# A change to a kernel

A Trainium2 kernel in Tile for eight cores. Each change is traced through the code before it is run; then its result is given, and at the end why.

## The inputs

From the reference program:

~~~python
kernel_name = 'mk_sandwich_d1_jaxref_r8_494994'
~~~

The reference program's inputs, by name, type and shape, before any split over the cores:

~~~text
L0_attn_x: bfloat16 [4, 1024, 128]
L0_attn_w_down_q: bfloat16 [64, 128]
L0_attn_w_down_kv: bfloat16 [64, 128]
L0_attn_w_up_q: bfloat16 [1024, 64]
L0_attn_w_up_k: bfloat16 [1024, 64]
L0_attn_w_up_v: bfloat16 [1024, 64]
L0_attn_w_out: bfloat16 [128, 1024]
L0_attn_ln_scale: bfloat16 [128]
L0_attn_ln_bias: bfloat16 [128]
L0_ffn_router_kernel_DE: bfloat16 [128, 8]
L0_ffn_kernel_gating_EDF: bfloat16 [8, 128, 256]
L0_ffn_kernel_up_EDF: bfloat16 [8, 128, 256]
L0_ffn_kernel_down_EFD: bfloat16 [8, 256, 128]
~~~

## The kernel

This version passes the check below. Lines that stand in the diff are not repeated here, as marked.

~~~python
# ... lines 1 to 14 stand in the diff
    inv = 1.0 / 10000.0 ** (np.arange(0, 64, 2, dtype=np.float32) / 64)
    fr = np.outer(np.arange(1024, dtype=np.float32), inv)
    cos = np.concatenate([np.cos(fr), np.cos(fr)], -1)[:, ::2].T
# ... lines 18 to 24 stand in the diff
            for two in range(2):
                row = h * 64 + 2 * i + two
# ... lines 27 to 33 stand in the diff
    out = outs[0]
    rope_np, cst_np = _tables()
    rope_d = nc.inline_tensor(rope_np, name="rope_tab")
    cst_d = nc.inline_tensor(cst_np, name="cst_tab")
    x_d = ins[pre + "x"]
    import contextlib
    st = contextlib.ExitStack()
    with st:
        cp = st.enter_context(tc.tile_pool(name="const", bufs=1))
# ... lines 43 to 325 stand in the diff
~~~

## The check

Each version is built for the chip and then run in the instruction-level simulator with its race detector on. The run must end, and the outputs must be finite and agree with the reference within bounds. A version can fail by a data race, a semaphore race, a deadlock, NaN or inf, wrong values, a read of memory that it has not written, or a refusal by the build. The simulator fills memory that was never written with NaN and refuses most reads of bytes that still belong to an earlier tile. Tile gives a tile its slot at its first write; tiles of one tag take their slots in the order in which the code first writes them, while other ready work may be reordered; a deadlock over slots is found when the kernel is built.

## Change 1, to the kernel above

~~~diff
--- before.py
+++ after.py
@@ -1,14 +1,15 @@
 import numpy as np
 from concourse import bass, mybir
 dt = mybir.dt
-F16, BF, F32, I32 = dt.float16, dt.bfloat16, dt.float32, dt.int32
+F16, BF, F32 = dt.float16, dt.bfloat16, dt.float32
 ACT = mybir.ActivationFunctionType
 ALU = mybir.AluOpType
-AX = mybir.AxisListType
 PSUM = bass.MemoryType.PSUM
 EPS = 1e-5
-NP_ = 8
-CHUNKS = [(0, 256), (256, 128), (384, 128)]
+NJ = 4
+OWN_POS = [0, 1, 5, 7]
+PAR_POS = [2, 3, 4, 6]
+SEGS = [(256, 256), (0, 128), (128, 128), (512, 256), (768, 128), (896, 128)]
 def input_shard_spec():
     return {"L0_attn_x": (("core_a", "core_b"), None, None)}
 def _tables():
@@ -18,7 +19,14 @@
     sin = np.concatenate([np.sin(fr), np.sin(fr)], -1)[:, ::2].T
     C = np.concatenate([cos, cos, cos, cos], 0)
     S = np.concatenate([-sin, sin, -sin, sin], 0)
-    rope = np.stack([C, S], 1).reshape(128, 2, 2, 512).transpose(2, 0, 1, 3)
+    tab = np.stack([C, S], 1)
+    rope = np.zeros((2, 128, 2, 1024), np.float32)
+    for half in range(2):
+        for t in range(4):
+            own = half * 512 + 4 * np.arange(128) + t
+            par = (1 - half) * 512 + 4 * np.arange(128) + t
+            rope[half, :, :, OWN_POS[t] * 128 : OWN_POS[t] * 128 + 128] = tab[:, :, own]
+            rope[half, :, :, PAR_POS[t] * 128 : PAR_POS[t] * 128 + 128] = tab[:, :, par]
     perm = np.zeros((128, 256), np.float32)
     for h in range(2):
         for i in range(32):
@@ -27,7 +35,7 @@
                 perm[row, h * 64 + two * 32 + i] = 1
                 perm[row, 128 + h * 64 + (1 - two) * 32 + i] = 1
     cst = np.concatenate([np.eye(128, dtype=np.float32), perm], 1)
-    return np.ascontiguousarray(rope).astype(np.float16), cst.astype(np.float16)
+    return rope.astype(np.float16), cst.astype(np.float16)
 def kernel(tc, ins, outs):
     nc = tc.nc
     pre = "L0_attn_"
@@ -43,283 +51,405 @@
         wp = st.enter_context(tc.tile_pool(name="work", bufs=3))
         pS = st.enter_context(tc.tile_pool(name="pS", bufs=2, space=PSUM))
         pO = st.enter_context(tc.tile_pool(name="pO", bufs=1, space=PSUM))
-        pM = st.enter_context(tc.tile_pool(name="pM", bufs=3, space=PSUM))
+        pM = st.enter_context(tc.tile_pool(name="pM", bufs=2, space=PSUM))
+        pY = st.enter_context(tc.tile_pool(name="pY", bufs=1, space=PSUM))
+        snd01 = cp.tile([128, 2, 128], F16, name="snd01")
+        snd2 = cp.tile([128, 1, 128], F16, name="snd2")
+        snd3 = cp.tile([128, 1, 128], F16, name="snd3")
+        rcv01 = cp.tile([128, 8, 256], F16, name="rcv01")
+        rcv2 = cp.tile([128, 8, 128], F16, name="rcv2")
+        rcv3 = cp.tile([128, 8, 128], F16, name="rcv3")
+        mine = cp.tile([128, 4, 128], BF, name="mine")
+        every = [cp.tile([128, 8, 128], BF, name=f"every{t}") for t in range(4)]
+        cc = st.enter_context(
+            tc.collective(
+                replica_groups=[list(range(8))],
+                shared_outs=[rcv01[:], rcv2[:], rcv3[:]] + [e[:] for e in every],
+                sems=7,
+            )
+        )
+        st.enter_context(tc.manual_schedule())
         def mm(o, l, r, start=True, stop=True, **kw):
             return nc.tensor.matmul(o, l, r, start=start, stop=stop, **kw)
-        def bank(dtype=F32, name="m"):
-            return pM.tile([128, 512 if dtype == F32 else 1024], dtype, name=name, tag="m")
+        def bank(tag="m", dtype=F32):
+            n = 512 if dtype == F32 else 1024
+            if tag == "m":
+                return pM.tile([128, n], dtype, name="bm", tag="m")
+            return pY.tile([128, n], dtype, name="by", tag="y")
         pid = nc.sync.partition_id()
         half = nc.sync.snap(pid & 1)
+        ppid = nc.gpsimd.partition_id()
+        ph = nc.gpsimd.snap(1 - (ppid & 1))
+        pr = nc.s_assert_within(ppid >> 1, 0, 3)
         x_sb = cp.tile([128, 8, 128], BF, name="x_sb")
         cst = cp.tile([128, 384], F16, name="cst")
-        rope = cp.tile([128, 2, 2, 512], F16, name="rope")
-        x3 = x_d[0, :, :].rearrange("(g t p) d -> g p t d", g=2, p=128)
-        nc.sync.dma_start(out=x_sb[:, 0:4, :], in_=x3[bass.ds(half, 1)].squeeze(0) if False else x_d[0, bass.ds(half * 512, 512), :].rearrange("(t p) d -> p t d", p=128))
+        rope = cp.tile([128, 2, 1024], F16, name="rope")
+        xo = x_d[0, bass.ds(half * 512, 512), :].rearrange("(p t) d -> p t d", t=4)
+        xp = x_d[0, bass.ds((1 - half) * 512, 512), :].rearrange("(p t) d -> p t d", t=4)
+        nc.sync.dma_start(out=x_sb[:, 0:2, :], in_=xo[:, 0:2, :])
+        nc.sync.dma_start(out=x_sb[:, 2:4, :], in_=xp[:, 0:2, :])
         wdn = cp.tile([128, 128], BF, name="wdn")
+        nc.scalar.dma_start(out=cst[:], in_=cst_d[:, :])
         nc.scalar.dma_start(out=wdn[0:64, :], in_=ins[pre + "w_down_q"][:, :])
         nc.scalar.dma_start(out=wdn[64:128, :], in_=ins[pre + "w_down_kv"][:, :])
-        nc.scalar.dma_start(out=cst[:], in_=cst_d[:, :])
         sb2 = cp.tile([128, 2], BF, name="sb2")
-        nc.scalar.dma_start(out=sb2[:, 0:1], in_=ins[pre + "ln_scale"][:].unsqueeze(1))
-        nc.scalar.dma_start(out=sb2[:, 1:2], in_=ins[pre + "ln_bias"][:].unsqueeze(1))
-        nc.sync.dma_start(out=x_sb[:, 4:8, :], in_=x_d[0, bass.ds((1 - half) * 512, 512), :].rearrange("(t p) d -> p t d", p=128))
-        wqk = cp.tile([128, 8, 128], BF, name="wqk")
-        nc.scalar.dma_start(out=wqk[:, :, 0:64], in_=ins[pre + "w_up_q"][:, :].rearrange("(t p) c -> p t c", p=128))
-        nc.scalar.dma_start(out=wqk[:, :, 64:128], in_=ins[pre + "w_up_k"][:, :].rearrange("(t p) c -> p t c", p=128))
-        nc.sync.dma_start(out=rope[:, 0, :, :], in_=rope_d[bass.ds(half, 1), :, :, :].rearrange("o p a b -> p (o a) b"))
-        nc.sync.dma_start(out=rope[:, 1, :, :], in_=rope_d[bass.ds(1 - half, 1), :, :, :].rearrange("o p a b -> p (o a) b"))
-        wo = cp.tile([128, 1024], BF, name="wo")
-        nc.gpsimd.dma_start(out=wo[:], in_=ins[pre + "w_out"][:, :])
-        wv = cp.tile([128, 8, 128], BF, name="wv")
+        nc.gpsimd.dma_start(out=sb2[:, 0:1], in_=ins[pre + "ln_scale"][:].unsqueeze(1))
+        nc.gpsimd.dma_start(out=sb2[:, 1:2], in_=ins[pre + "ln_bias"][:].unsqueeze(1))
+        wqk = cp.tile([128, 4, 128], BF, name="wqk")
+        nc.sync.dma_start(out=wqk[:, :, 0:64], in_=ins[pre + "w_up_q"][bass.ds(half * 512, 512), :].rearrange("(t p) c -> p t c", p=128))
+        nc.sync.dma_start(out=wqk[:, :, 64:128], in_=ins[pre + "w_up_k"][bass.ds(half * 512, 512), :].rearrange("(t p) c -> p t c", p=128))
+        nc.sync.dma_start(out=x_sb[:, 4::2, :], in_=xp[:, 2:4, :])
+        nc.sync.dma_start(out=x_sb[:, 5::2, :], in_=xo[:, 2:4, :])
+        for a in range(2):
+            nc.sync.dma_start(
+                out=rope[:, :, 512 * a : 512 * a + 512],
+                in_=rope_d[bass.ds(half, 1), :, :, 512 * a : 512 * a + 512].rearrange("o p a b -> p (o a) b"),
+            )
+        cka = cp.tile([128, 8, 65], F16, name="cka")
+        nc.gpsimd.memset(cka[:, :, 64:65], 1.0)
+        wv = cp.tile([128, 4, 128], BF, name="wv")
         nc.gpsimd.memset(wv[:], 0.0)
-        wv_d = ins[pre + "w_up_v"][:, :].rearrange("(t h p) c -> h p t c", h=2, p=64)
-        nc.gpsimd.dma_start(out=wv[0:64, :, 0:64], in_=wv_d[0])
-        nc.gpsimd.dma_start(out=wv[64:128, :, 64:128], in_=wv_d[1])
-        wr = cp.tile([128, 8], BF, name="wr")
-        nc.gpsimd.dma_start(out=wr[:], in_=ins["L0_ffn_router_kernel_DE"][:, :])
-        wg = cp.tile([128, 8, 256], BF, name="wg")
-        wu = cp.tile([128, 8, 256], BF, name="wu")
-        wdw = cp.tile([128, 8, 2, 128], BF, name="wdw")
-        nc.gpsimd.dma_start(out=wg[:], in_=ins["L0_ffn_kernel_gating_EDF"][:, :, :].rearrange("e d f -> d e f"))
-        nc.gpsimd.dma_start(out=wu[:], in_=ins["L0_ffn_kernel_up_EDF"][:, :, :].rearrange("e d f -> d e f"))
-        nc.gpsimd.dma_start(out=wdw[:], in_=ins["L0_ffn_kernel_down_EFD"][:, :, :].rearrange("e (a p) d -> p e a d", p=128))
+        nhalf = cp.tile([128, 4], F32, name="nhalf")
+        nc.gpsimd.memset(nhalf[:], -0.5)
         ident = cst[:, 0:128]
         perm = cst[:, 128:384]
-        def rsqrt(o, v, n, mul, add):
-            a = wp.tile([128, n], F32, name="rs_a")
-            t = wp.tile([128, n], F32, name="rs_t")
-            nc.vector.tensor_scalar(a[:], v, mul, add, ALU.mult, ALU.add)
-            nc.vector.tensor_scalar(t[:].bitcast(I32), a[:].bitcast(I32), 1, None, ALU.logical_shift_right)
-            nc.vector.tensor_scalar(o.bitcast(I32), t[:].bitcast(I32), -1.0, float(0x5F3759DF), ALU.mult, ALU.add)
-            for _ in range(3):
-                nc.vector.tensor_mul(t[:], o, o)
-                nc.vector.scalar_tensor_tensor(t[:], t[:], -0.5, a[:], ALU.mult, ALU.mult)
-                nc.vector.scalar_tensor_tensor(o, t[:], 1.5, o, ALU.add, ALU.mult)
-        def stats(src, n, name):
-            bs = wp.tile([128, n, 6], F32, name=name + "_bs")
-            mv = wp.tile([128, n, 2], F32, name=name + "_mv")
-            for i in range(n):
-                nc.vector.bn_stats(bs[:, i, :], src(i))
-                nc.vector.bn_aggr(mv[:, i, :], bs[:, i, :])
-            return mv
-        mvx = cp.tile([128, 8, 2], F32, name="mvx")
-        rh = cp.tile([128, 8], F32, name="rh")
-        ry = cp.tile([128, 4], F32, name="ry")
-        xn = cp.tile([128, 8, 128], F16, name="xn")
-        xnT = cp.tile([128, 1024], F16, name="xnT")
-        y_sb = cp.tile([128, 4, 128], F32, name="y_sb")
         wdT = cp.tile([128, 128], F16, name="wdT")
         sbf = cp.tile([128, 2], F32, name="sbf")
         bet = cp.tile([128, 1], F32, name="bet")
         nc.vector.tensor_copy(sbf[:], sb2[:])
-        ps = bank()
+        ps = bank("y")
         mm(ps[:, 0:128], wdn[:], ident)
         wdTu = cp.tile([128, 128], BF, name="wdTu")
         nc.scalar.copy(wdTu[:], ps[:, 0:128])
-        nc.vector.tensor_scalar(wdT[:], ps[:, 0:128], sbf[:, 0:1], None, ALU.mult)
-        ps = bank()
-        mm(ps[:, 0:1], wdTu[:], sb2[:, 1:2])
-        nc.vector.tensor_copy(bet[:], ps[:, 0:1])
+        nc.vector.tensor_scalar(wdT[:], ps[:, 0:128], sbf[:, 0:1], float((1.0 + EPS) ** -0.5), ALU.mult, ALU.mult)
+        mm(ps[:, 256:257], wdTu[:], sb2[:, 1:2])
+        nc.vector.tensor_copy(bet[:], ps[:, 256:257])
+        bsx = cp.tile([128, 8, 6], F32, name="bsx")
+        mvx = cp.tile([128, 8, 2], F32, name="mvx")
+        rh = cp.tile([128, 8], F32, name="rh")
+        ry = cp.tile([128, 8], F32, name="ry")
+        xn = cp.tile([128, 8, 128], F16, name="xn")
+        xnT = cp.tile([128, 1024], F16, name="xnT")
         cT = cp.tile([128, 1024], F16, name="cT")
-        cka = cp.tile([128, 8, 65], F16, name="cka")
-        nc.gpsimd.memset(cka[:, :, 64:65], 1.0)
-        bsx = cp.tile([128, 8, 6], F32, name="bsx")
-        for g in range(2):
+        wT = cp.tile([128, 4, 256], BF, name="wT")
+        def g_stats(g):
             for i in range(4 * g, 4 * g + 4):
                 nc.vector.bn_stats(bsx[:, i, :], x_sb[:, i, :])
+            for i in range(4 * g, 4 * g + 4):
                 nc.vector.bn_aggr(mvx[:, i, :], bsx[:, i, :])
-            rsqrt(rh[:, 4 * g : 4 * g + 4], mvx[:, 4 * g : 4 * g + 4, 1], 4, 1.0 + EPS, EPS * EPS)
-            pt = bank(F16)
+            s = slice(4 * g, 4 * g + 4)
+            nc.vector.tensor_scalar(rh[:, s], mvx[:, s, 1], float(EPS * EPS / (1.0 + EPS)), None, ALU.add)
+            nc.gpsimd.tensor_tensor(rh[:, s], rh[:, s], nhalf[:, 0:4], ALU.pow)
+        def g_norm(g):
+            pt = bank("m", F16)
             for i in range(4 * g, 4 * g + 4):
                 nc.vector.tensor_scalar(xn[:, i, :], x_sb[:, i, :], mvx[:, i, 0:1], rh[:, i : i + 1], ALU.subtract, ALU.mult)
                 nc.tensor.transpose(pt[:, (i % 4) * 128 : (i % 4) * 128 + 128], xn[:, i, :], ident)
+            nc.scalar.copy(xnT[:, 512 * g : 512 * g + 512], pt[:, 0:512])
+        def g_lat(g):
             sl = slice(512 * g, 512 * g + 512)
-            nc.scalar.copy(xnT[:, sl], pt[:, 0:512])
-            pc = bank()
+            pc = bank("y")
             mm(pc[:], wdT[:], xnT[:, sl])
-            nc.vector.tensor_scalar(cT[:, sl], pc[:], bet[:, 0:1], None, ALU.add)
-            pt = bank(F16)
+            nc.scalar.activation(cT[:, sl], pc[:], ACT.Identity, bias=bet[:, 0:1])
+        def g_cka(g):
+            pt = bank("y", F16)
             for i in range(4):
-                nc.tensor.transpose(pt[:, i * 128 : i * 128 + 128], cT[:, 512 * g + i * 128 : 512 * g + i * 128 + 128], ident)
-            nc.scalar.copy(cka[:, 4 * g : 4 * g + 4, 0:64], pt[:, 0:512].rearrange("p (t c) -> p t c", t=4)[:, :, 64:128])
-        wT = cp.tile([128, 8, 256], BF, name="wT")
-        for j2 in range(4):
-            ps = bank()
+                c0 = 512 * g + i * 128
+                nc.tensor.transpose(pt[:, i * 128 : i * 128 + 128], cT[:, c0 : c0 + 128], ident)
+            nc.vector.tensor_copy(cka[:, 4 * g : 4 * g + 4, 0:64], pt[:, 0:512].rearrange("p (t c) -> p t c", t=4)[:, :, 64:128])
+        kT = [cp.tile([128, 1024], F16, name=f"kT{j}") for j in range(NJ)]
+        qT = [cp.tile([128, 1024], F16, name=f"qT{j}") for j in range(NJ)]
+        ntag = [0]
+        def unit(j, isk, u, eng=None, tags=("m", "m", "y")):
+            lo = 64 if isk else 0
+            cs = slice(256 * u, 256 * u + 256)
+            p = bank(tags[ntag[0] % len(tags)])
+            ntag[0] += 1
+            for s in range(2):
+                mm(p[:, 256 * s : 256 * s + 256], wT[lo : lo + 64, j, 128 * s : 128 * s + 128], cT[lo : lo + 64, cs])
+            t = wp.tile([128, 2, 256], F16, name="rp", bufs=4)
+            nc.vector.tensor_mul(t[:], p[:].rearrange("p (s c) -> p s c", s=2), rope[:, :, cs])
+            (eng or nc.gpsimd).tensor_add((kT if isk else qT)[j][:, cs], t[:, 0, :], t[:, 1, :])
+        rl_all = cp.tile([128, 8, 8], F32, name="rl_all")
+        blocks = []
+        for si, (q0, C) in enumerate(SEGS):
+            for j in range(NJ):
+                nb = 4 if C == 256 else 2
+                for b in range(nb):
+                    blocks.append((si, q0, C, j, b, nb))
+        Sb, Pb, Ob, Onb = {}, {}, {}, {}
+        def QK(i):
+            if i >= len(blocks):
+                return
+            si, q0, C, j, b, nb = blocks[i]
+            S = Sb[i] = pS.tile([128, 2, 512], F32, name="S")
+            nk = 512 // C
+            for kk in range(nk):
+                kt = b * nk + kk
+                for h in range(2):
+                    r = slice(64 * h, 64 * h + 64)
+                    mm(S[:, h, kk * C : kk * C + C], kT[j][r, kt * 128 : kt * 128 + 128], qT[j][r, q0 : q0 + C])
+        def EXP(i):
+            P = Pb[i] = wp.tile([128, 2, 512], BF, name="P")
+            nc.scalar.activation(P[:], Sb.pop(i)[:], ACT.Exp, scale=0.125)
+        def PV(i):
+            si, q0, C, j, b, nb = blocks[i]
+            nk, nq = 512 // C, C // 128
+            P = Pb.pop(i)
+            if b == 0:
+                Ob[0] = pO.tile([128, 512], F32, name="O")
+            Ov = Ob[0][:, 0 : 2 * nq * 66].rearrange("p (h t c) -> p h t c", h=2, t=nq)
+            for kk in range(nk):
+                kt = b * nk + kk
+                for h in range(2):
+                    for t in range(nq):
+                        mm(
+                            Ov[:, h, t, 0:65],
+                            P[:, h, kk * C + t * 128 : kk * C + t * 128 + 128],
+                            cka[:, kt, :],
+                            start=(kt == 0 and h == 0 and t == 0),
+                            stop=(kt == 7 and h == 1 and t == nq - 1),
+                            skip_group_check=True,
+                        )
+            if b == nb - 1:
+                if j == 0:
+                    Onb[si] = wp.tile([128, nq, 512], F16, name="On", bufs=3)
+                On = Onb[si]
+                t0 = q0 // 128
+                rl = rl_all[:, t0 : t0 + nq, 2 * j : 2 * j + 2].rearrange("p t h -> p h t")
+                nc.vector.reciprocal(rl, Ov[:, :, :, 64])
+                for h in range(2):
+                    nc.vector.tensor_tensor(
+                        On[:, :, j * 128 + h * 64 : j * 128 + h * 64 + 64],
+                        Ov[:, h, :, 0:64],
+                        rl[:, h, :].unsqueeze(2).to_broadcast([128, nq, 64]),
+                        ALU.mult,
+                    )
+        wo = cp.tile([128, 512], BF, name="wo")
+        M = cp.tile([128, 4, 128], F16, name="M")
+        wr = cp.tile([128, 8], BF, name="wr")
+        wg = cp.tile([128, 8, 256], BF, name="wg")
+        wu = cp.tile([128, 8, 256], BF, name="wu")
+        wdw = cp.tile([128, 8, 2, 128], BF, name="wdw")
+        def late_loads():
+            for t in (wo[0:1, 0:1], wr[0:1, 0:1], wg[0:1, 0, 0:1], wu[0:1, 0, 0:1], wdw[0:1, 0, 0, 0:1]):
+                nc.vector.tensor_copy(t, cT[0:1, 1023:1024])
+            nc.sync.dma_start(out=wo[:], in_=ins[pre + "w_out"][:, bass.ds(half * 512, 512)])
+            wv_d = ins[pre + "w_up_v"][bass.ds(half * 512, 512), :].rearrange("(t h p) c -> h p t c", h=2, p=64)
+            nc.sync.dma_start(out=wv[0:64, :, 0:64], in_=wv_d[0])
+            nc.sync.dma_start(out=wv[64:128, :, 64:128], in_=wv_d[1])
+            nc.sync.dma_start(out=wr[:], in_=ins["L0_ffn_router_kernel_DE"][:, :])
+            nc.sync.dma_start(out=wg[:], in_=ins["L0_ffn_kernel_gating_EDF"][:, :, :].rearrange("e d f -> d e f"))
+            nc.sync.dma_start(out=wu[:], in_=ins["L0_ffn_kernel_up_EDF"][:, :, :].rearrange("e d f -> d e f"))
+            nc.sync.dma_start(out=wdw[:], in_=ins["L0_ffn_kernel_down_EFD"][:, :, :].rearrange("e (a p) d -> p e a d", p=128))
+        y_sb = cp.tile([128, 4, 128], F32, name="y_sb")
+        def build_M():
+            for t in range(4):
+                i = OWN_POS[t]
+                nc.gpsimd.tensor_scalar(ry[:, t : t + 1], mvx[:, i, 1:2], EPS, None, ALU.add)
+            nc.gpsimd.tensor_tensor(ry[:, 0:4], ry[:, 0:4], nhalf[:, 0:4], ALU.pow)
+            woT = cp.tile([128, 4, 128], BF, name="woT")
+            ps = bank("m")
+            for k in range(4):
+                mm(ps[:, k * 128 : k * 128 + 128], wo[:, k * 128 : k * 128 + 128], ident)
+            yield
+            nc.vector.tensor_copy(woT[:].rearrange("p a b -> p (a b)"), ps[:])
+            yield
+            ps = bank("m")
+            for k in range(4):
+                mm(ps[:, k * 128 : k * 128 + 128], wv[:, k, :], woT[:, k, :])
+            for t in range(4):
+                i = OWN_POS[t]
+                nc.gpsimd.tensor_scalar(y_sb[:, t, :], x_sb[:, i, :], mvx[:, i, 0:1], ry[:, t : t + 1], ALU.subtract, ALU.mult)
+            yield
+            nc.vector.tensor_copy(M[:].rearrange("p a b -> p (a b)"), ps[:])
+        def out_proj(On, t, res):
+            pt = bank("m", F16)
+            for j in range(NJ):
+                nc.tensor.transpose(pt[:, j * 128 : j * 128 + 128], On[:, t, j * 128 : j * 128 + 128], ident)
+            yield
+            OnT = wp.tile([128, 4, 128], F16, name="OnT")
+            nc.vector.tensor_copy(OnT[:].rearrange("p a b -> p (a b)"), pt[:, 0:512])
+            yield
+            ao_ps = bank("y")
+            for j in range(NJ):
+                mm(ao_ps[:, 0:128], OnT[:, j, :], M[:, j, :], start=(j == 0), stop=(j == NJ - 1))
+            yield
+            res.append(ao_ps)
+        sem_of = {}
+        def send_partial(On, tiles, snd, rcv, sem):
+            for t in tiles:
+                res = []
+                yield from out_proj(On, t, res)
+                nc.vector.tensor_copy(snd[:, t, :], res[0][:, 0:128])
+            inc = cc.remote_dma_broadcast_einops(rcv[:], snd[:].rearrange("p t d -> p (t d)"), remote_sem=cc.sems[sem], repeat="R p f -> S p R f")
+            cc.wait_inc(cc.sems[sem], inc, acquire=[rcv[:]])
+        def ln_rstd(src):
+            bs = wp.tile([128, 6], F32, name="bs", bufs=4)
+            mv = wp.tile([128, 2], F32, name="mv", bufs=6)
+            r = wp.tile([128, 1], F32, name="r", bufs=6)
+            nc.vector.bn_stats(bs[:], src)
+            nc.vector.bn_aggr(mv[:], bs[:])
+            nc.vector.tensor_scalar(r[:], mv[:, 1:2], EPS, None, ALU.add)
+            nc.gpsimd.tensor_tensor(r[:], r[:], nhalf[:, 0:1], ALU.pow)
+            return mv[:, 0:1], r[:]
+        def tail(On, ti, t, rcv_ap, wait=0):
+            for _ in range(wait):
+                yield
+            res = []
+            yield from out_proj(On, ti, res)
+            yr = wp.tile([128, 128], F32, name="yr")
+            rcv, rs = rcv_ap
+            rv = rcv[:].rearrange("p (a b) f -> p a b f", b=2)[:, bass.ds(pr, 1), bass.ds(ph, 1), rs * 128 : rs * 128 + 128]
+            nc.gpsimd.tensor_add(yr[:].unsqueeze(1).unsqueeze(1), y_sb[:, t : t + 1, :].unsqueeze(1), rv)
+            ao = wp.tile([128, 128], F32, name="ao")
+            nc.vector.tensor_add(ao[:], res[0][:, 0:128], yr[:])
+            m, r = ln_rstd(ao[:])
+            yield
+            x1 = wp.tile([128, 128], F32, name="x1")
+            nc.vector.tensor_scalar(x1[:], ao[:], m, r, ALU.subtract, ALU.mult)
+            nc.vector.tensor_add(x1[:], x1[:], x_sb[:, OWN_POS[t], :])
+            m, r = ln_rstd(x1[:])
+            yield
+            th = wp.tile([128, 128], F16, name="th")
+            nc.vector.tensor_scalar(th[:], x1[:], m, r, ALU.subtract, ALU.mult)
+            pt = bank("y", F16)
+            nc.tensor.transpose(pt[:, 0:128], th[:], ident)
+            yield
+            tT = wp.tile([128, 128], F16, name="tT")
+            nc.vector.tensor_copy(tT[:], pt[:, 0:128])
+            yield
+            pl = bank("y")
+            mm(pl[:, 0:8], tT[:], wr[:])
+            yield
+            def gate_up(e):
+                p = bank("m")
+                for f in range(2):
+                    mm(p[:, f * 128 : f * 128 + 128], wg[:, e, f * 128 : f * 128 + 128], tT[:])
+                for f in range(2):
+                    mm(p[:, 256 + f * 128 : 384 + f * 128], wu[:, e, f * 128 : f * 128 + 128], tT[:])
+                return p
+            lg = wp.tile([128, 8], F32, name="lg")
+            nc.vector.tensor_copy(lg[:], pl[:, 0:8])
+            srt = wp.tile([128, 8], F32, name="srt")
+            nc.vector.max(srt[:], lg[:])
+            nm = wp.tile([128, 1], F32, name="nm")
+            nc.vector.tensor_scalar(nm[:], srt[:, 0:1], -1.0, None, ALU.mult)
+            ex = wp.tile([128, 8], F32, name="ex")
+            sm = wp.tile([128, 1], F32, name="sm")
+            nc.scalar.activation(ex[:], srt[:], ACT.Exp, bias=nm[:, 0:1], accum_out=sm[:, 0:1])
+            pgu = gate_up(0)
+            yield
+            d = wp.tile([128, 1], F32, name="d")
+            nc.vector.reciprocal(sm[:], sm[:])
+            nc.vector.scalar_tensor_tensor(d[:], ex[:, 1:2], -1.0, sm[:], ALU.add, ALU.mult)
+            tt = wp.tile([128, 1], F32, name="tt")
+            nc.scalar.activation(tt[:], d[:], ACT.Tanh, scale=-0.5)
+            W = wp.tile([128, 8], F32, name="W")
+            acc = wp.tile([128, 128], F32, name="acc")
+            prev = None
+            for e in range(9):
+                if e < 8:
+                    tg = wp.tile([128, 256], F16, name="tg")
+                    nc.scalar.activation(tg[:], pgu[:, 0:256], ACT.Tanh, scale=0.5)
+                    nxt = gate_up(e + 1) if e < 7 else None
+                if e == 0:
+                    w2 = wp.tile([128, 2], F32, name="w2")
+                    W2 = wp.tile([128, 8], F32, name="W2")
+                    nc.vector.tensor_scalar(w2[:, 0:1], tt[:], -0.25, 0.25, ALU.mult, ALU.add)
+                    nc.vector.tensor_scalar(w2[:, 1:2], tt[:], 0.5, None, ALU.mult)
+                    nc.vector.tensor_scalar(W2[:], lg[:], srt[:, 1:2], w2[:, 0:1], ALU.is_ge, ALU.mult)
+                    nc.vector.tensor_scalar(W[:], lg[:], srt[:, 0:1], w2[:, 1:2], ALU.is_equal, ALU.mult)
+                    nc.vector.tensor_add(W[:], W[:], W2[:])
+                if prev is not None:
+                    pe_, hh_ = prev
+                    py = bank("y")
+                    for f in range(2):
+                        mm(py[:, 0:128], hh_[:, f * 128 : f * 128 + 128], wdw[:, pe_, f, :], start=(f == 0), stop=(f == 1))
+                if e < 8:
+                    nc.vector.scalar_tensor_tensor(tg[:], tg[:], 1.0, pgu[:, 0:256], ALU.add, ALU.mult)
+                    hh = wp.tile([128, 256], F16, name="hh")
+                    nc.vector.tensor_mul(hh[:], tg[:], pgu[:, 256:512])
+                if prev is not None:
+                    if pe_ == 0:
+                        nc.vector.tensor_scalar(acc[:], py[:, 0:128], W[:, 0:1], None, ALU.mult)
+                    else:
+                        nc.vector.scalar_tensor_tensor(acc[:], py[:, 0:128], W[:, pe_ : pe_ + 1], acc[:], ALU.mult, ALU.add)
+                if e < 8:
+                    prev = (e, hh)
+                    pgu = nxt
+                    yield
+            m, r = ln_rstd(acc[:])
+            yield
+            nc.vector.tensor_scalar(acc[:], acc[:], m, r, ALU.subtract, ALU.mult)
+            nc.vector.tensor_add(mine[:, t, :], acc[:], x1[:])
+            sem = cc.sems[3 + t]
+            inc = cc.remote_dma_broadcast_einops(every[t][:], mine[:, t, :], remote_sem=sem, repeat="R p f -> S p R f")
+            cc.wait_inc(sem, inc, acquire=[every[t][:]])
+            ov = out[:, :, :].flatten_outer_dims().rearrange("(r p t) d -> t p r d", r=8, p=128)
+            nc.sync.dma_start(out=ov[t], in_=every[t][:])
+        g_stats(0)
+        g_norm(0)
+        for j2 in range(2):
+            ps = bank("m")
             for k in range(2):
                 mm(ps[:, k * 256 : k * 256 + 256], wqk[:, 2 * j2 + k, :], perm)
-            dst = wT[:, 2 * j2 : 2 * j2 + 2, :].rearrange("p a b -> p (a b)")
-            nc.scalar.copy(dst, ps[:])
-        kT = [cp.tile([128, 1024], F16, name=f"kT{j}") for j in range(NP_)]
-        qT = [cp.tile([128, 512], F16, name=f"qT{j}") for j in range(NP_)]
-        def rope_proj(j, lo, g, dst):
-            p1, p2 = bank(), bank()
-            rhs = cT[lo : lo + 64, 512 * g : 512 * g + 512]
-            mm(p1[:], wT[lo : lo + 64, j, 0:128], rhs)
-            mm(p2[:], wT[lo : lo + 64, j, 128:256], rhs)
-            t1 = wp.tile([128, 512], F16, name="rp1")
-            t2 = wp.tile([128, 512], F16, name="rp2")
-            nc.vector.tensor_mul(t1[:], p1[:], rope[:, g, 0, :])
-            nc.vector.tensor_mul(t2[:], p2[:], rope[:, g, 1, :])
-            eng = nc.vector if j == 0 else nc.gpsimd
-            eng.tensor_add(dst, t1[:], t2[:])
-        def build_M():
-            woT = cp.tile([128, 8, 128], BF, name="woT")
-            M = cp.tile([128, 8, 128], F16, name="M")
-            for a in range(2):
-                ps = bank()
-                for k in range(4):
-                    mm(ps[:, k * 128 : k * 128 + 128], wo[:, (4 * a + k) * 128 : (4 * a + k) * 128 + 128], ident)
-                nc.vector.tensor_copy(woT[:, 4 * a : 4 * a + 4, :].rearrange("p a b -> p (a b)"), ps[:])
-            for a in range(2):
-                ps = bank()
-                for k in range(4):
-                    mm(ps[:, k * 128 : k * 128 + 128], wv[:, 4 * a + k, :], woT[:, 4 * a + k, :])
-                nc.vector.tensor_copy(M[:, 4 * a : 4 * a + 4, :].rearrange("p a b -> p (a b)"), ps[:])
-            return M
-        mine = cp.tile([128, 4, 128], BF, name="mine")
-        rl_all = cp.tile([128, 4, 16], F32, name="rl_all")
-        M = None
-        def attn_pair(q0, C, j, On):
-            nq, nk = C // 128, 512 // C
-            t0 = q0 // 128
-            O = pO.tile([128, 512], F32, name="O")
-            Ov = O[:, 0 : 2 * nq * 66].rearrange("p (h t c) -> p h t c", h=2, t=nq)
-            for g in range(8 // nk):
-                S = pS.tile([128, 2, 512], F32, name="S")
-                P = wp.tile([128, 2, 512], BF, name="P")
-                for kk in range(nk):
-                    kt = g * nk + kk
-                    for h in range(2):
-                        r = slice(64 * h, 64 * h + 64)
-                        mm(S[:, h, kk * C : kk * C + C], kT[j][r, kt * 128 : kt * 128 + 128], qT[j][r, q0 : q0 + C])
-                nc.scalar.activation(P[:], S[:], ACT.Exp, scale=0.125)
-                for kk in range(nk):
-                    kt = g * nk + kk
-                    for h in range(2):
-                        for t in range(nq):
-                            mm(
-                                Ov[:, h, t, 0:65],
-                                P[:, h, kk * C + t * 128 : kk * C + t * 128 + 128],
-                                cka[:, kt, :],
-                                start=(kt == 0 and h == 0 and t == 0),
-                                stop=(kt == 7 and h == 1 and t == nq - 1),
-                                skip_group_check=True,
-                            )
-            rl = rl_all[:, t0 : t0 + nq, 2 * j : 2 * j + 2].rearrange("p t h -> p h t")
-            nc.vector.reciprocal(rl, Ov[:, :, :, 64])
-            for h in range(2):
-                nc.vector.tensor_tensor(
-                    On[:, 0:nq, j * 128 + h * 64 : j * 128 + h * 64 + 64],
-                    Ov[:, h, :, 0:64],
-                    rl[:, h, :].unsqueeze(2).to_broadcast([128, nq, 64]),
-                    ALU.mult,
-                )
-        def tail(q0, C, On):
-            nq = C // 128
-            t0 = q0 // 128
-            ntok = C
-            ao_ps = bank(name="ao")
-            for t in range(nq):
-                pt = bank(F16)
-                for j in range(8):
-                    nc.tensor.transpose(pt[:, j * 128 : j * 128 + 128], On[:, t, j * 128 : j * 128 + 128], ident)
-                OnT = wp.tile([128, 8, 128], F16, name="OnT")
-                nc.vector.tensor_copy(OnT[:].rearrange("p a b -> p (a b)"), pt[:])
-                for j in range(8):
-                    mm(ao_ps[:, t * 128 : t * 128 + 128], OnT[:, j, :], M[:, j, :], start=(j == 0), stop=(j == 7))
-            ao = wp.tile([128, nq, 128], F32, name="ao")
-            nc.vector.tensor_add(ao[:], ao_ps[:, 0 : nq * 128].rearrange("p (t d) -> p t d", t=nq), y_sb[:, t0 : t0 + nq, :])
-            mv = stats(lambda i: ao[:, i, :], nq, "s1")
-            r1 = wp.tile([128, nq], F32, name="r1")
-            rsqrt(r1[:], mv[:, :, 1], nq, 1.0, EPS)
-            x1 = wp.tile([128, nq, 128], F32, name="x1")
-            for t in range(nq):
-                nc.vector.tensor_scalar(x1[:, t, :], ao[:, t, :], mv[:, t, 0:1], r1[:, t : t + 1], ALU.subtract, ALU.mult)
-            nc.vector.tensor_add(x1[:], x1[:], x_sb[:, t0 : t0 + nq, :])
-            mv2 = stats(lambda i: x1[:, i, :], nq, "s2")
-            r2 = wp.tile([128, nq], F32, name="r2")
-            rsqrt(r2[:], mv2[:, :, 1], nq, 1.0, EPS)
-            th = wp.tile([128, nq, 128], F16, name="th")
-            pt = bank(F16)
-            for t in range(nq):
-                nc.vector.tensor_scalar(th[:, t, :], x1[:, t, :], mv2[:, t, 0:1], r2[:, t : t + 1], ALU.subtract, ALU.mult)
-                nc.tensor.transpose(pt[:, t * 128 : t * 128 + 128], th[:, t, :], ident)
-            tT = wp.tile([128, ntok], F16, name="tT")
-            nc.vector.tensor_copy(tT[:], pt[:, 0:ntok])
-            pl = bank(name="pl")
-            for t in range(nq):
-                mm(pl[:, t * 8 : t * 8 + 8], tT[:, t * 128 : t * 128 + 128], wr[:])
-            lg = wp.tile([128, nq, 8], F32, name="lg")
-            nc.vector.tensor_copy(lg[:], pl[:, 0 : 8 * nq].rearrange("p (t e) -> p t e", t=nq))
-            srt = wp.tile([128, nq, 8], F32, name="srt")
-            for t in range(nq):
-                nc.vector.max(srt[:, t, :], lg[:, t, :])
-            ex = wp.tile([128, nq, 8], F32, name="ex")
-            nc.vector.tensor_tensor(ex[:], srt[:], srt[:, :, 0:1].to_broadcast([128, nq, 8]), ALU.subtract)
-            nc.scalar.activation(ex[:], ex[:], ACT.Exp)
-            sm = wp.tile([128, nq], F32, name="sm")
-            nc.vector.reduce_sum(sm[:], ex[:], axis=AX.X)
-            nc.vector.reciprocal(sm[:], sm[:])
-            d = wp.tile([128, nq], F32, name="d")
-            nc.vector.scalar_tensor_tensor(d[:], ex[:, :, 1], -1.0, sm[:], ALU.add, ALU.mult)
-            z = wp.tile([128, nq], F32, name="z")
-            nc.scalar.activation(z[:], d[:], ACT.Exp)
-            w1 = wp.tile([128, nq], F32, name="w1")
-            w2 = wp.tile([128, nq], F32, name="w2")
-            nc.vector.tensor_scalar(w1[:], z[:], 2.0, 2.0, ALU.mult, ALU.add)
-            nc.vector.reciprocal(w1[:], w1[:])
-            nc.vector.tensor_mul(w2[:], w1[:], z[:])
-            W = wp.tile([128, nq, 8], F32, name="W")
-            W2 = wp.tile([128, nq, 8], F32, name="W2")
-            for t in range(nq):
-                nc.vector.tensor_scalar(W[:, t, :], lg[:, t, :], srt[:, t, 0:1], w1[:, t : t + 1], ALU.is_equal, ALU.mult)
-                nc.vector.tensor_scalar(W2[:, t, :], lg[:, t, :], srt[:, t, 1:2], w2[:, t : t + 1], ALU.is_equal, ALU.mult)
-            nc.vector.tensor_add(W[:], W[:], W2[:])
-            acc = wp.tile([128, nq, 128], F32, name="acc")
-            for e in range(8):
-                pg, pu = bank(name="pg"), bank(name="pu")
-                for f in range(2):
-                    mm(pg[:, f * ntok : f * ntok + ntok], wg[:, e, f * 128 : f * 128 + 128], tT[:])
-                    mm(pu[:, f * ntok : f * ntok + ntok], wu[:, e, f * 128 : f * 128 + 128], tT[:])
-                n2 = 2 * ntok
-                th_ = wp.tile([128, n2], F16, name="th_")
-                hh = wp.tile([128, n2], F16, name="hh")
-                nc.scalar.activation(th_[:], pg[:, 0:n2], ACT.Tanh, scale=0.5)
-                nc.vector.scalar_tensor_tensor(th_[:], th_[:], 1.0, pg[:, 0:n2], ALU.add, ALU.mult)
-                nc.vector.tensor_mul(hh[:], th_[:], pu[:, 0:n2])
-                py = bank(name="py")
-                for t in range(nq):
-                    for f in range(2):
-                        mm(py[:, t * 128 : t * 128 + 128], hh[:, f * ntok + t * 128 : f * ntok + t * 128 + 128], wdw[:, e, f, :], start=(f == 0), stop=(f == 1))
-                for t in range(nq):
-                    if e == 0:
-                        nc.vector.tensor_scalar(acc[:, t, :], py[:, t * 128 : t * 128 + 128], W[:, t, e : e + 1], None, ALU.mult)
-                    else:
-                        nc.vector.scalar_tensor_tensor(acc[:, t, :], py[:, t * 128 : t * 128 + 128], W[:, t, e : e + 1], acc[:, t, :], ALU.mult, ALU.add)
-            mv3 = stats(lambda i: acc[:, i, :], nq, "s3")
-            r3 = wp.tile([128, nq], F32, name="r3")
-            rsqrt(r3[:], mv3[:, :, 1], nq, 1.0, EPS)
-            for t in range(nq):
-                nc.vector.tensor_scalar(acc[:, t, :], acc[:, t, :], mv3[:, t, 0:1], r3[:, t : t + 1], ALU.subtract, ALU.mult)
-            nc.vector.tensor_add(mine[:, t0 : t0 + nq, :], acc[:], x1[:])
-        for ci, (q0, C) in enumerate(CHUNKS):
-            On = wp.tile([128, 2, 1024], F16, name="On")
-            for j in range(NP_):
-                if ci == 0:
-                    rope_proj(j, 0, 0, qT[j][:])
-                    rope_proj(j, 64, 0, kT[j][:, 0:512])
-                    rope_proj(j, 64, 1, kT[j][:, 512:1024])
-                    if j == 1:
-                        rsqrt(ry[:], mvx[:, 0:4, 1], 4, 1.0, EPS)
-                        for i in range(4):
-                            nc.gpsimd.tensor_scalar(y_sb[:, i, :], x_sb[:, i, :], mvx[:, i, 0:1], ry[:, i : i + 1], ALU.subtract, ALU.mult)
-                        M = build_M()
-                attn_pair(q0, C, j, On)
-            tail(q0, C, On)
-        every = cp.tile([128, 8, 512], BF, name="every")
-        with tc.collective(replica_groups=[list(range(8))], shared_outs=[every[:]], sems=1) as cc:
-            (recv,) = cc.sems
-            cc.remote_dma_broadcast_einops(every[:], mine[:].rearrange("p t d -> p (t d)"), remote_sem=recv, repeat="R p f -> S p R f")
-            cc.wait_inc(recv, 16, acquire=[every[:]])
-        ov = out[:, :, :].flatten_outer_dims().rearrange("(r t p) d -> p r t d", r=8, p=128)
-        nc.sync.dma_start(out=ov, in_=every[:].rearrange("p r (t d) -> p r t d", t=4))
+            nc.scalar.copy(wT[:, 2 * j2 : 2 * j2 + 2, :].rearrange("p a b -> p (a b)"), ps[:])
+        g_lat(0)
+        g_stats(1)
+        unit(0, False, 1, nc.vector)
+        unit(0, True, 0, nc.vector)
+        g_norm(1)
+        QK(0)
+        unit(0, True, 1, nc.vector)
+        g_lat(1)
+        QK(1)
+        g_cka(0)
+        late_loads()
+        bg = []
+        nblk = len(blocks)
+        first_unit = {0: (1, 0), 1: (0, 0), 3: (2, 0), 4: (3, 0)}
+        for i in range(nblk):
+            if i == 0:
+                unit(0, True, 2, nc.vector)
+            EXP(i)
+            QK(i + 2)
+            if i == 0:
+                unit(0, True, 3, nc.vector)
+                g_cka(1)
+            if i + 4 < nblk:
+                si, q0, C, j, b, nb = blocks[i + 4]
+                tags = ("m", "m", "y") if i < 16 else ("m",)
+                if b == 0 and si in first_unit:
+                    unit(j, False, first_unit[si][0], tags=tags)
+                if si == 0:
+                    unit(j, True, b, tags=tags)
+            PV(i)
+            si, q0, C, j, b, nb = blocks[i]
+            if i == 10:
+                bg.append(build_M())
+            for g in list(bg):
+                try:
+                    next(g)
+                except StopIteration:
+                    bg.remove(g)
+            if j == NJ - 1 and b == nb - 1:
+                On = Onb[si]
+                if si == 0:
+                    bg.append(send_partial(On, (0, 1), snd01, rcv01, 0))
+                elif si in (1, 2):
+                    t = si - 1
+                    bg.append(tail(On, 0, t, (rcv01, t)))
+                elif si == 3:
+                    bg.append(send_partial(On, (0,), snd2, rcv2, 1))
+                    bg.append(tail(On, 1, 2, (rcv2, 0), wait=4))
+                elif si == 4:
+                    bg.append(send_partial(On, (0,), snd3, rcv3, 2))
+                else:
+                    bg.append(tail(On, 0, 3, (rcv3, 0)))
+        while bg:
+            for g in list(bg):
+                try:
+                    next(g)
+                except StopIteration:
+                    bg.remove(g)
~~~

### Trace

1. The hunks in diff order.
- Header: `NP_` becomes `NJ = 4`; `OWN_POS`, `PAR_POS` and `SEGS` are new.
- `_tables`: `rope` is reordered to [2, 128, 2, 1024].
- Pools: `pM` drops to 2 buffers and `pY` arrives with 1. `cc` opens early with seven semaphores and seven shared buffers, then `tc.manual_schedule()` is entered.
- Loads: tokens by `(p t)`, half of the heads' weights, `wv` zeroed.
- LayerNorm: `rsqrt` becomes `ALU.pow` on gpsimd with `nhalf`.
- Attention: split into `unit`, `QK`, `EXP`, `PV`.
- `late_loads`, `build_M`, `out_proj`, `send_partial` and `tail` follow; the last four are generators.
- Driver: 64 blocks, with one `next` per live generator per block.

2. PSUM banks. `pS` holds [128, 2, 512] F32, which is 4 KiB or two banks, times 2 is 4. `pO` has 1, `pM` 2 and `pY` 1. The total is 8, all of PSUM, so space is not the fault. The important fact is that tag "y" owns exactly one bank.

3. Token positions. `xp[:, 0:2]` goes to positions 2 and 3, `x_sb[:, 4::2]` (4, 6) takes `xp[:, 2:4]`, and `x_sb[:, 5::2]` (5, 7) takes `xo[:, 2:4]`. This matches `OWN_POS` [0, 1, 5, 7] and `PAR_POS` [2, 3, 4, 6]. Segment (256, 256) is two partner tiles and is sent. (0, 128) and (128, 128) are own tiles. (512, 256) is position 4 (sent), then 5 (own). Indices agree with the `rope` columns.

4. Are K and Q written before `QK` reads them? `QK(0)` reads `kT[0][:, 0:256]` and `qT[0][:, 256:512]`; `unit(0, True, 0)` and `unit(0, False, 1)` precede it. `QK(1)` needs key unit 1, also issued. Key unit 2 is issued in block 0 before `QK(2)`, and unit 3 in that block before `QK(3)`. For j = 1, block 4's first units are issued at i = 0, ahead of `QK(4)` at i = 2. Closed by program order of the writes.

5. Gate weights. `d` is p2 − p1, and `tt` is tanh((p1 − p2)/2). `w2[:, 0:1]` is 0.25 − 0.25·tt, and the top expert gets an extra 0.5·tt, giving 0.25 + 0.25·tt. These are half of the two softmax weights, as in the old 1/(2 + 2z). Values hold.

6. Exchange. Each of the three partial sends has its own semaphore 0 to 2, and each output tile uses `cc.sems[3 + t]`. Every `wait_inc` uses its own returned `inc` and acquires its own buffer, so one semaphore serves one transfer. No second increment can meet a wait.

7. `pS` rotation: `QK(i + 2)` follows `EXP(i)`, which is the last reader of the slot it reuses. ScalarE can finish `EXP(i)` without that new matmul, so no cycle arises there.

8. Next, generator lifetimes. Blocks: segment 0 is i = 0..15, segment 1 is 16..23, segment 2 is 24..31, segment 3 is 32..47. A generator is appended after the `for g in list(bg)` loop, so it first runs in the following block.
- `send_partial` for segment 0 runs its steps at i = 16..22.
- `tail` for t = 0 is appended at i = 23 and starts at i = 24.
- `tail` for t = 1 is appended at i = 31 and starts at i = 32.

9. Steps of one `tail`, counted by `yield`.
- Step 1: transposes into "m". Step 2: the `OnT` copy.
- Step 3: `ao_ps = bank("y")` and its matmuls, then a yield with the bank unread.
- Step 4: `nc.vector.tensor_add(ao[:], res[0][:, 0:128], yr[:])` reads it.
- Step 5: `x1`. Step 6: `pt = bank("y", F16)` is written. Step 7: it is read.
- Step 8: `pl` is written into "y". Step 9: it is read, and `gate_up(0)` is issued.
- Step 10 is e = 0, step 11 is e = 1, step 12 is e = 2, up to step 17 for e = 7. Steps 18 and 19 finish.
Steps from 11 on each take `py = bank("y")`, and VectorE reads it in the same step.
So the first tail spans i = 24..42 and the second starts at i = 32. They overlap for eleven blocks.

10. Can the overlap exhaust "m"? At i = 32 the first tail's step 9 holds `gate_up(0)`, and the second's step 1 holds its transposes. At i = 33 `gate_up(1)` needs a slot. VectorE's `hh` multiply frees the older one without needing `gate_up(1)`. That write only waits.

11. Does the overlap cross on "y"? Block i = 34: the first tail runs step 11, and its `py` is written and read. Then the second tail runs step 3: its matmuls fill `ao_ps` in the only "y" bank, and it yields. Block i = 35: the first tail is first in `bg`, so step 12 (e = 2) is issued before the second tail's step 4. In step 12 the TensorE writes `py` for expert 1. The slot can be freed only after the `tensor_add` of `ao_ps`, which stands later in program order.

12. VectorE's order in block 35: the `scalar_tensor_tensor` on `tg`, the `hh` multiply, then `nc.vector.scalar_tensor_tensor(acc[:], py[:, 0:128], ...)`, and only then the second tail's `tensor_add`. The accumulate waits for the `py` matmul, the matmul waits for the slot, and the slot waits for the `tensor_add` behind the accumulate on the same engine. The Trainium skill states that the VectorE queue is strict FIFO, so on this order the cycle closes.

13. Could scheduling lift the `tensor_add` ahead? An ordinary priority scheduler could, since it does not need `py`. But `st.enter_context(tc.manual_schedule())` covers the whole body, and its name says the written order is kept. The definition is not printed, which leaves some doubt. The pattern repeats: the second tail's `pt` is written at i = 37, before the first tail's `py` at i = 38, and `pl` at i = 39, before `py` at i = 40.

14. Weighing. Tables, positions, semaphores and PSUM size all close. The crossing on the single "y" bank at block 35 is deterministic in written order and would be met when slots are assigned, before any value is computed. The gpsimd `pow` is a smaller legality doubt that no printed line decides. The forecast is a deadlock over the "y" slot.

Verdict before the run: it deadlocks (chance of passing: 30 in 100).

### Result

The version deadlocked.

~~~text
concourse.bass_interp.DeadlockException: Deadlock detected!
Tile by_1265 (needed by I-1266, InstMatmult from kernel.py::73) is waiting for a slot of tag 'y' of pool 'pY' (bufs=1); all of that tag's slots are held by by_1234.
If the tiles on a line above must be live at the same time, raise bufs= for their tag or give some of them another tag.
Core 0, ins I-1267, InstMatmult from kernel.py::73 deadlocked waiting for instruction I-1266, InstMatmult from kernel.py::73 to start in instruction I-1267
Core 0, ins I-1271, InstTensorScalarPtr from kernel.py::377 deadlocked waiting for instruction I-1267, InstMatmult from kernel.py::73 to complete in instruction I-1271
Core 0, ins I-1275, InstTensorTensor from kernel.py::306 deadlocked waiting for instruction I-1271, InstTensorScalarPtr from kernel.py::377 to start in instruction I-1275
Core 0, ins I-1279, InstBNStats from kernel.py::291 deadlocked waiting for instruction I-1275, InstTensorTensor from kernel.py::306 to complete in instruction I-1279
Core 0, ins I-1280, InstBNStatsAggregate from kernel.py::292 deadlocked waiting for instruction I-1279, InstBNStats from kernel.py::291 to complete in instruction I-1280
Core 0, ins I-1281, InstTensorScalarPtr from kernel.py::293 deadlocked waiting for instruction I-1280, InstBNStatsAggregate from kernel.py::292 to complete in instruction I-1281
Core 0, ins I-1282, InstTensorTensor from kernel.py::294 deadlocked waiting for instruction I-1281, InstTensorScalarPtr from kernel.py::293 to complete in instruction I-1282
Core 0, ins I-1286, InstMatmult from kernel.py::73 deadlocked waiting for instruction I-1267, InstMatmult from kernel.py::73 to start in instruction I-1286
Core 0, ins I-1288, InstMatmult from kernel.py::73 dead
~~~

## Trying a fix

Steps 11 and 12 found this fault. by_1234 is the second tail's `ao_ps`, by_1265 the expert `py`; line 377 accumulates it, ahead of the `tensor_add` at line 306. The `yield` lines behind `ao_ps`, `pt` and `pl` hold "y" across turns, so all three go.

~~~diff
--- before.py
+++ after.py
@@ -275,5 +275,4 @@
             for j in range(NJ):
                 mm(ao_ps[:, 0:128], OnT[:, j, :], M[:, j, :], start=(j == 0), stop=(j == NJ - 1))
-            yield
             res.append(ao_ps)
         sem_of = {}
@@ -316,5 +315,4 @@
             pt = bank("y", F16)
             nc.tensor.transpose(pt[:, 0:128], th[:], ident)
-            yield
             tT = wp.tile([128, 128], F16, name="tT")
             nc.vector.tensor_copy(tT[:], pt[:, 0:128])
@@ -322,5 +320,4 @@
             pl = bank("y")
             mm(pl[:, 0:8], tT[:], wr[:])
-            yield
             def gate_up(e):
                 p = bank("m")
~~~

Every "y" tile is now read before another generator can write one, so its slot wait points only backwards. The tails stay eight blocks apart: `gate_up(0)` of the second meets e = 7 of the first at block 37. "m" still has its two banks; a unit never meets both a held `pgu` and a held `pt`. No bank is added. A race or a wrong value hidden behind the deadlock is the remaining risk. Chance of passing: 76 in 100.

The patched version passed the check.

The run confirms that with the three `yield` lines gone the cycle on "y" does not close and no second fault shows; it was not on a chip. The patch cures the fault and gives up the turn between matmul and read at three places; no hunk was tested alone. "The tails stay eight blocks apart" holds for the first two; the third makes its four waiting turns in blocks 48 to 51 and takes its first step at block 52, and the fourth starts in the first turn of the closing `while bg:` loop, after the last block, 63. `pgu` in `pM` still crosses turns.

## Why change 1 failed

Two rules decide the case, in the written order that `tc.manual_schedule()` keeps. A tile of a tag with `bufs=1` can be written first only when the last use of the tile before it, here its last reader, has finished; the message shows this wait. VectorE's queue is strict FIFO, as the Trainium skill's page on the TensorEngine states. Before the change `pM` had three slots, and `tail` was a plain function that no other tail could interleave.

On a chip. The build stops while the instructions are being ordered, so no program exists and nothing reaches a chip.

The trace in hindsight. Steps 9, 11 and 12 decided it. Two steps contain false words. Step 8: "A generator is appended after the `for g in list(bg)` loop" fails for `build_M`, appended before it at i = 10 and first run in that block. Step 9: "Steps from 11 on each take `py = bank("y")`" holds for 11 to 18; step 19 takes none. Neither touches the cause.

Step 13 rested on the unprinted `manual_schedule`; the message shows the `tensor_add` waiting for the accumulate to start, as in the written order. The `pow` doubt of step 14 is settled for the check: the patched version keeps those lines and passed.

To carry over. When generators in fixed order yield between the write and the read of a tile, and can so hold all slots of a shared tag, list by turn who next writes the tag before each pending read. Then check whether the pending read needs, through data or through the order of an engine, anything that waits for that write. Here the new tile's own reader stood ahead of the pending read on VectorE.
